# Second attention and start of the feed-forward: new places for the activation transposes, the gate/up steps run beside attention, and the last tile's quantisation

A Trainium2 kernel in Tile, reviewed for correctness before it was run.

## The reference

~~~python
import numpy as np
import jax
import jax.numpy as jnp
def _softmax(x, axis=-1):
    return jax.nn.softmax(x, axis=axis)
def _gelu(x):
    return jax.nn.gelu(x, approximate=True)
def _silu(x):
    return jax.nn.silu(x)
def _sigmoid(x):
    return jax.nn.sigmoid(x)
def _layernorm(x, axis=-1, eps=1e-05):
    m = jnp.mean(x, axis=axis, keepdims=True)
    v = jnp.var(x, axis=axis, keepdims=True)
    return (x - m) / jnp.sqrt(v + eps)
def _scatter_add(tgt, idx, src, axis=0):
    return tgt.at[idx].add(src)
def _segment_sum(src, seg, n):
    return jax.ops.segment_sum(src, seg, n)
kernel_name = 'mk_perceiver_d1_seqx_r4_2cb2ee'
def setup_inputs(seed: int=0):
    np.random.seed(seed)
    _w = jnp.asarray
    def _rec_inputs():
        import jax
        import jax.numpy as jnp
        _rk = jax.random.key(seed)
        x = 7.22e-05 + 1 * jax.random.normal(jax.random.fold_in(_rk, 1), (16, 64, 1024), jnp.float32)
        _lenS = 64 - jax.random.randint(jax.random.fold_in(_rk, 7), (16,), 0, max(1, 64 // 4) + 1, jnp.int32)
        _lenS2 = 1024 - jax.random.randint(jax.random.fold_in(_rk, 8), (16,), 0, max(1, 1024 // 4) + 1, jnp.int32)
        _ctx_4096P = jax.random.normal(jax.random.fold_in(_rk, 11), (16, 16, 1024), jnp.float32)
        _ctx_4096c = jax.random.dirichlet(jax.random.fold_in(_rk, 511), 0.3 * jnp.ones((16,), jnp.float32), (16, 1024))
        _ctx_4096t = jnp.einsum('bsk,bkd->bsd', _ctx_4096c, _ctx_4096P)
        _ctx_4096t = _ctx_4096t * jax.lax.rsqrt(jnp.mean(jnp.square(_ctx_4096t)) + 1e-12) * 0.953939
        ctx_4096 = 4.13588e-05 + 0.999923 * (_ctx_4096t + 0.3 * jax.random.normal(jax.random.fold_in(_rk, 611), (16, 1024, 1024), jnp.float32))
        return (x, ctx_4096)
    x, ctx_4096 = _rec_inputs()
    def _L0_xattn_setup():
        import jax, jax.numpy as jnp
        import numpy as np
        DIM = 1024
        NUM_HEADS = 32
        NUM_KV_HEADS = 8
        HEAD_DIM = DIM // NUM_HEADS
        KV_DIM = DIM // (NUM_HEADS // NUM_KV_HEADS)
        B, S = (1, 512)
        key = jax.random.key(seed)
        ks = jax.random.split(key, 7)
        w_scale = DIM ** (-0.5)
        return {'query': jax.random.normal(ks[0], (B, S, DIM), jnp.float32), 'key': jax.random.normal(ks[1], (B, S, DIM), jnp.float32), 'value': jax.random.normal(ks[2], (B, S, DIM), jnp.float32), 'Wq': jax.random.normal(ks[3], (DIM, DIM), jnp.float32) * w_scale, 'Wk': jax.random.normal(ks[4], (DIM, KV_DIM), jnp.float32) * w_scale, 'Wv': jax.random.normal(ks[5], (DIM, KV_DIM), jnp.float32) * w_scale, 'Wo': jax.random.normal(ks[6], (DIM, DIM), jnp.float32) * w_scale}
    _L0_xattn_all = _L0_xattn_setup()
    _L0_xattn_in = {k: v for k, v in _L0_xattn_all.items() if k in ('Wq', 'Wk', 'Wv', 'Wo')}
    del _L0_xattn_all
    def _L0_attn_setup():
        import jax, jax.numpy as jnp
        import numpy as np
        EMBED = 1024
        H = 32
        KV = 8
        D = EMBED // H
        REP = H // KV
        def _rope(t, cos, sin):
            t = t.reshape(*t.shape[:-1], 2, D // 2)
            t1, t2 = (t[..., 0, :], t[..., 1, :])
            return jnp.concatenate([t1 * cos - t2 * sin, t1 * sin + t2 * cos], axis=-1)
        key = jax.random.key(seed)
        ks = jax.random.split(key, 7)
        B, S = (1, 512)
        x = jax.random.normal(ks[0], (B, S, EMBED), dtype=jnp.float32)
        wq = jax.random.normal(ks[1], (EMBED, EMBED), dtype=jnp.float32) * 0.02
        bq = jax.random.normal(ks[2], (EMBED,), dtype=jnp.float32) * 0.02
        wk = jax.random.normal(ks[3], (EMBED, KV * D), dtype=jnp.float32) * 0.02
        bk = jax.random.normal(ks[4], (KV * D,), dtype=jnp.float32) * 0.02
        wv = jax.random.normal(ks[5], (EMBED, KV * D), dtype=jnp.float32) * 0.02
        bv = jax.random.normal(ks[6], (KV * D,), dtype=jnp.float32) * 0.02
        return {'x': x, 'wq': wq, 'bq': bq, 'wk': wk, 'bk': bk, 'wv': wv, 'bv': bv}
    _L0_attn_all = _L0_attn_setup()
    _L0_attn_in = {k: v for k, v in _L0_attn_all.items() if k in ('wq', 'bq', 'wk', 'bk', 'wv', 'bv')}
    del _L0_attn_all
    def _L0_ffn_setup():
        import jax, jax.numpy as jnp
        import numpy as np
        import math
        SQRT7 = math.sqrt(7.0)
        EPS = 1e-05
        def int4_quant(x):
            beta = jnp.mean(jnp.abs(x), axis=-1, keepdims=True)
            x_q = jnp.clip(jnp.round(x * SQRT7 / (beta + EPS)), -8, 7)
            return x_q * (beta * SQRT7) / SQRT7
        def int8_quant(x):
            gamma = jnp.max(jnp.abs(x), axis=-1, keepdims=True)
            x_q = jnp.clip(jnp.round(x * 127.0 / (gamma + EPS)), -128, 127)
            return x_q * gamma / 127.0
        def bitlinear(x, w, scale):
            w_mean = jnp.mean(jnp.abs(w))
            w_q = jnp.clip(jnp.round(w / (w_mean + EPS)), -1.0, 1.0)
            w_eff = w_q * w_mean * scale
            return jnp.einsum('...i,oi->...o', x, w_eff)
        key = jax.random.key(seed)
        ks = jax.random.split(key, 4)
        H, I = (1024, 2752)
        B, S = (2, 512)
        x = jax.random.normal(ks[0], (B, S, H), dtype=jnp.float32)
        w_gate = jax.random.uniform(ks[1], (I, H), jnp.float32, -1.0, 1.0) / np.sqrt(H)
        w_up = jax.random.uniform(ks[2], (I, H), jnp.float32, -1.0, 1.0) / np.sqrt(H)
        w_down = jax.random.uniform(ks[3], (H, I), jnp.float32, -1.0, 1.0) / np.sqrt(I)
        ones = jnp.ones((1,), jnp.float32)
        return {'x': x, 'w_gate': w_gate, 'w_up': w_up, 'w_down': w_down, 's_gate': ones, 's_up': ones, 's_down': ones}
    _L0_ffn_all = _L0_ffn_setup()
    _L0_ffn_in = {k: v for k, v in _L0_ffn_all.items() if k in ('w_gate', 'w_up', 'w_down', 's_gate', 's_up', 's_down')}
    del _L0_ffn_all
    return {'x': x, 'ctx_4096': ctx_4096, 'L0_xattn_Wq': _L0_xattn_in['Wq'], 'L0_xattn_Wk': _L0_xattn_in['Wk'], 'L0_xattn_Wv': _L0_xattn_in['Wv'], 'L0_xattn_Wo': _L0_xattn_in['Wo'], 'L0_attn_wq': _L0_attn_in['wq'], 'L0_attn_bq': _L0_attn_in['bq'], 'L0_attn_wk': _L0_attn_in['wk'], 'L0_attn_bk': _L0_attn_in['bk'], 'L0_attn_wv': _L0_attn_in['wv'], 'L0_attn_bv': _L0_attn_in['bv'], 'L0_ffn_w_gate': _L0_ffn_in['w_gate'], 'L0_ffn_w_up': _L0_ffn_in['w_up'], 'L0_ffn_w_down': _L0_ffn_in['w_down'], 'L0_ffn_s_gate': _L0_ffn_in['s_gate'], 'L0_ffn_s_up': _L0_ffn_in['s_up'], 'L0_ffn_s_down': _L0_ffn_in['s_down']}
def reference(x, ctx_4096, L0_xattn_Wq, L0_xattn_Wk, L0_xattn_Wv, L0_xattn_Wo, L0_attn_wq, L0_attn_bq, L0_attn_wk, L0_attn_bk, L0_attn_wv, L0_attn_bv, L0_ffn_w_gate, L0_ffn_w_up, L0_ffn_w_down, L0_ffn_s_gate, L0_ffn_s_up, L0_ffn_s_down):
    import jax
    import jax.numpy as jnp
    def _L0_xattn_ref(query, key, value, Wq, Wk, Wv, Wo):
        import jax, jax.numpy as jnp
        import numpy as np
        DIM = 1024
        NUM_HEADS = 32
        NUM_KV_HEADS = 8
        HEAD_DIM = DIM // NUM_HEADS
        KV_DIM = DIM // (NUM_HEADS // NUM_KV_HEADS)
        B, S = (1, 512)
        b, sq, _ = query.shape
        _, sk, _ = key.shape
        rep = NUM_HEADS // NUM_KV_HEADS
        q = (query @ Wq).reshape(b, sq, NUM_HEADS, HEAD_DIM).transpose(0, 2, 1, 3)
        k = (key @ Wk).reshape(b, sk, NUM_KV_HEADS, HEAD_DIM).transpose(0, 2, 1, 3)
        v = (value @ Wv).reshape(b, sk, NUM_KV_HEADS, HEAD_DIM).transpose(0, 2, 1, 3)
        k = jnp.repeat(k, rep, axis=1)
        v = jnp.repeat(v, rep, axis=1)
        scale = HEAD_DIM ** (-0.5)
        scores = jnp.einsum('bhqd,bhkd->bhqk', q, k) * scale
        probs = jax.nn.softmax(scores, axis=-1)
        out = jnp.einsum('bhqk,bhkd->bhqd', probs, v)
        out = out.transpose(0, 2, 1, 3).reshape(b, sq, DIM)
        return out @ Wo
    def _L0_attn_ref(x, wq, bq, wk, bk, wv, bv):
        import jax, jax.numpy as jnp
        import numpy as np
        EMBED = 1024
        H = 32
        KV = 8
        D = EMBED // H
        REP = H // KV
        def _rope(t, cos, sin):
            t = t.reshape(*t.shape[:-1], 2, D // 2)
            t1, t2 = (t[..., 0, :], t[..., 1, :])
            return jnp.concatenate([t1 * cos - t2 * sin, t1 * sin + t2 * cos], axis=-1)
        B, S, E = x.shape
        xq = (x @ wq + bq).reshape(B, S, H, D)
        xk = (x @ wk + bk).reshape(B, S, KV, D)
        xv = (x @ wv + bv).reshape(B, S, KV, D)
        inv_freq = 1.0 / 10000.0 ** (jnp.arange(0, D, 2, dtype=jnp.float32) / D)
        ang = jnp.arange(S, dtype=jnp.float32)[:, None] * inv_freq[None, :]
        cos, sin = (jnp.cos(ang)[:, None, :], jnp.sin(ang)[:, None, :])
        q = _rope(xq, cos, sin)
        k = _rope(xk, cos, sin)
        k = jnp.repeat(k, REP, axis=2)
        v = jnp.repeat(xv, REP, axis=2)
        scores = jnp.einsum('bqhd,bkhd->bhqk', q, k) / jnp.sqrt(jnp.float32(D))
        probs = jax.nn.softmax(scores.astype(jnp.float32), axis=-1)
        out = jnp.einsum('bhqk,bkhd->bqhd', probs, v).reshape(B, S, E)
        return out
    def _L0_ffn_ref(x, w_gate, w_up, w_down, s_gate, s_up, s_down):
        import jax, jax.numpy as jnp
        import numpy as np
        import math
        SQRT7 = math.sqrt(7.0)
        EPS = 1e-05
        def int4_quant(x):
            beta = jnp.mean(jnp.abs(x), axis=-1, keepdims=True)
            x_q = jnp.clip(jnp.round(x * SQRT7 / (beta + EPS)), -8, 7)
            return x_q * (beta * SQRT7) / SQRT7
        def int8_quant(x):
            gamma = jnp.max(jnp.abs(x), axis=-1, keepdims=True)
            x_q = jnp.clip(jnp.round(x * 127.0 / (gamma + EPS)), -128, 127)
            return x_q * gamma / 127.0
        def bitlinear(x, w, scale):
            w_mean = jnp.mean(jnp.abs(w))
            w_q = jnp.clip(jnp.round(w / (w_mean + EPS)), -1.0, 1.0)
            w_eff = w_q * w_mean * scale
            return jnp.einsum('...i,oi->...o', x, w_eff)
        xq = int4_quant(x)
        gate = bitlinear(xq, w_gate, s_gate)
        up = bitlinear(xq, w_up, s_up)
        gate = jnp.square(jax.nn.relu(gate))
        inter = int8_quant(up * gate)
        return bitlinear(inter, w_down, s_down)
    x = x + _L0_xattn_ref(_layernorm(x, axis=-1), ctx_4096, ctx_4096, L0_xattn_Wq, L0_xattn_Wk, L0_xattn_Wv, L0_xattn_Wo)
    x = x + _L0_attn_ref(_layernorm(x, axis=-1), L0_attn_wq, L0_attn_bq, L0_attn_wk, L0_attn_bk, L0_attn_wv, L0_attn_bv)
    x = x + _L0_ffn_ref(_layernorm(x, axis=-1), L0_ffn_w_gate, L0_ffn_w_up, L0_ffn_w_down, L0_ffn_s_gate, L0_ffn_s_up, L0_ffn_s_down)
    return x
_drawn_inputs = setup_inputs
def setup_inputs(seed=0):
    import zlib
    import numpy as np
    out = dict(_drawn_inputs(seed))
    spreads = {}
    factors = {'L0_attn_bq': 3.548, 'L0_attn_bk': 4.228}
    for name, (base, spread) in spreads.items():
        noise = np.random.default_rng([zlib.crc32(name.encode()), seed]).standard_normal(out[name].shape)
        drawn = base * np.exp(spread * noise) if base else spread * noise
        out[name] = jnp.asarray(drawn.astype(out[name].dtype))
    for name, factor in factors.items():
        out[name] = (out[name] * factor).astype(out[name].dtype)
    return out
~~~

## The kernel before

This version passed the check below.

Parts that the change does not touch are left out, as marked.

~~~python
import math
from contextlib import ExitStack
import numpy as np
import concourse.bass as bass
import concourse.tile as tile
from concourse import bass_isa, mybir
from concourse.masks import make_identity
from concourse._compat import with_exitstack
F32 = mybir.dt.float32
BF = mybir.dt.bfloat16
F8 = mybir.dt.float8e4
AF = mybir.ActivationFunctionType
ALU = mybir.AluOpType
AX = mybir.AxisListType
PSUM = bass.MemoryType.PSUM
DRAM = bass.MemoryType.DRAM
P = 128
DIM = 1024
B = 16
NQ = 64
NK = 1024
NT = B * NQ // P
KC = DIM // P
HD = 32
KVD = 256
INTER = 2752
NCH = 8
CW = INTER // NCH
NIC = (INTER + P - 1) // P
LAST = INTER - (NIC - 1) * P
NW = INTER * DIM
EPS = 1e-5
SCALE = HD ** -0.5
SQRT7 = math.sqrt(7.0)
MAGIC = 12582912.0
ARENA = 201.125
# ... lines 37 to 58 left out
):
    nc = tc.nc
    const = ctx.enter_context(tc.tile_pool(name="const", bufs=1))
    small = ctx.enter_context(tc.tile_pool(name="small", bufs=6))
    arenap = ctx.enter_context(tc.tile_pool(name="arena", bufs=1))
    ps_t = ctx.enter_context(tc.tile_pool(name="ps_t", bufs=1, space=PSUM))
    ps_m = ctx.enter_context(tc.tile_pool(name="ps_m", bufs=1, space=PSUM))
    ps_w_closed = ExitStack()
    ps_w = ps_w_closed.enter_context(tc.tile_pool(name="ps_w", bufs=1, space=PSUM))
    turns = {"t": 0, "m": 0, "four": 0}
    def t_tile(shape, dtype, name, n=None):
        turns["t"] ^= 1
        n = turns["t"] if n is None else n
        return ps_t.tile(shape, dtype, tag=f"t{n}", name=name)
    def m_tile(name):
        turns["m"] ^= 1
        return ps_m.tile([P, 512], F32, tag=f"m{turns['m']}", name=name)
    def four_tile(name):
        turns["four"] = (turns["four"] + 1) % 4
        if turns["four"] < 2:
            return ps_m.tile([P, 512], F32, tag=f"m{turns['four']}", name=name)
        return t_tile([P, 512], F32, name, turns["four"] - 2)
    def bank(n, name):
        if n == 2:
            return t_tile([P, 512], F32, name, 1)
        return ps_m.tile([P, 512], F32, tag=f"m{n}", name=name)
    arena = arenap.tile([P, int(ARENA * 256)], F32, name="arena")
# ... lines 86 to 103 left out
    ident = const.tile([P, P], F32, name="ident")
    make_identity(nc, ident)
    ident_b = const.tile([P, P], BF, name="ident_b")
    neg_half = const.tile([P, 1], F32, name="neg_half")
    nc.gpsimd.memset(neg_half, -0.5)
    ones = const.tile([P, HD], F32, name="ones")
    nc.vector.memset(ones, 1.0)
    pick = const.tile([P, 2, HD], F32, name="pick")
# ... lines 112 to 114 left out
    minus = const.tile([P, P], BF, name="minus")
    nc.vector.memset(minus, -1.0)
    bq_sb = const.tile([P, 8], F32, name="bq_sb")
    bk_sb = const.tile([P, 2], F32, name="bk_sb")
    asum = const.tile([P, 3, 2 * NCH], F32, name="asum")
    tot = const.tile([P, 3], F32, name="tot")
    wmean = const.tile([P, 3], F32, name="wmean")
    inverse = const.tile([P, 3], F32, name="inverse")
    magic = const.tile([P, 2], F32, name="magic")
    for i, c in enumerate((MAGIC, -MAGIC)):
        nc.vector.memset(magic[:, i : i + 1], c)
    wscale = const.tile([P, 3], F32, name="wscale")
    beta = const.tile([P, NT], F32, name="beta")
    cgate = const.tile([P, NT], F32, name="cgate")
    cup = const.tile([P, NT], F32, name="cup")
    dram = ctx.enter_context(tc.tile_pool(name="dram", bufs=1, space=DRAM))
    ternary = [
        [dram.tile([P, INTER], F8, name=f"ternary{m}_{c}") for c in range(NCH)] for m in range(2)
    ]
    ternary_d = dram.tile([NCH, P, INTER], F8, name="ternary2")
    ternary.append([ternary_d[c] for c in range(NCH)])
    spilled = [dram.tile([P, DIM], F32, name=f"spilled{t}") for t in range(NT)]
    results = [dram.tile([P, DIM], F32, name=f"results{t}") for t in range(NT - 2)]
    tops2 = [dram.tile([2, 2048], F32, name=f"tops2_{i}") for i in range(2)]
    tops = [dram.tile([1, 1024], F32, name=f"tops{i}") for i in range(2)]
# ... lines 140 to 147 left out
    def layernorm_scale(src, name):
        stats = small.tile([P, 2, 6], F32, tag="stats", name=f"st_{name}")
        for i in range(2):
            nc.vector.bn_stats(stats[:, i, :], src[:, bass.ts(i, 512)])
        mv = small.tile([P, 2], F32, tag="mv", name=f"mv_{name}")
        nc.vector.bn_aggr(mv, stats.rearrange("p a b -> p (a b)"))
        ve = small.tile([P, 1], F32, tag="ve", name=f"ve_{name}")
        nc.vector.tensor_scalar_add(ve, mv[:, 1:2], EPS)
        rstd = small.tile([P, 1], F32, tag="rstd", name=f"rs_{name}")
# ... lines 157 to 182 left out
    def load(src):
        st = stream.next([KC, 512])
        nc.sync.dma_start(st, src)
        return st
    def load_queries(st, src, engine, pieces):
        n = 4 // pieces
        for i in range(pieces):
            engine.dma_start(st[:, i * n : (i + 1) * n], src[:, i * n : (i + 1) * n])
        return st
    def matmul_steps(out, lhsT, rhs, done, pieces=2):
        made = []
        def piece(i):
            if i == 0:
                made.append(out())
            for k in range(i * KC // pieces, (i + 1) * KC // pieces):
                nc.tensor.matmul(
                    made[0], lhsT=lhsT(k), rhs=rhs(k), start=(k == 0), stop=(k == KC - 1)
                )
            if i == pieces - 1:
                done(made[0])
        return [lambda i=i: piece(i) for i in range(pieces)]
    wkvs = place(96, [KC, 512])
    first = stream.next([KC, 512])
# ... lines 206 to 214 left out
    for t in range(NT // 2, NT):
        load_x(x1[t], t)
    for i, s in enumerate((sg, su, sd)):
        nc.sync.dma_start(wscale[:, i : i + 1], s.to_broadcast([P, 1]))
    nc.sync.dma_start(bq_sb, bq)
# ... lines 220 to 238 left out
    def query(half, g, r, xT):
        dst = early[half][:, :, g, :, r, :]
        return matmul_steps(
            lambda: m_tile(f"q_{half}_{g}_{r}"),
            lambda k: wqs[g][:, r, k, :],
            lambda k: xT[k // 4][:, k % 4, :],
# ... lines 245 to 251 left out
    def project(b):
# ... lines 253 to 255 left out
        def keys(h, g):
            return matmul_steps(
                lambda: m_tile(f"k_{b}_{h}_{g}"),
                lambda k: wkvs[:, k, bass.ts(g, P)],
                lambda k: ctx_halves[b, h][:, k, :],
                lambda ps: nc.scalar.copy(kT[:, g, bass.ts(h, 512)], ps),
            )
        def values(h, kt):
            ps = m_tile(f"v_{b}_{h}_{kt}")
            for k in range(KC):
                nc.tensor.matmul(
# ... lines 267 to 296 left out
    def project_fast(b):
# ... lines 298 to 308 left out
        def product(name, n, weights, what, done, first=True):
            def piece(i):
                if i == 0 and first:
                    held[n] = bank(n, f"{name}_{b}")
# ... lines 313 to 321 left out
                if i == 1:
                    done(held[n])
            return [lambda: piece(0), lambda: piece(1)]
        def values(h, kts, n):
            def piece(i):
                if i == 0:
                    held[n] = bank(n, f"v_{b}_{h}_{kts[0]}")
# ... lines 329 to 337 left out
                if i == 2 * len(kts) - 1:
# ... lines 339 to 341 left out
                    )
            return [lambda i=i: piece(i) for i in range(2 * len(kts))]
        def copy(out):
            return lambda ps: nc.scalar.copy(out, ps)
# ... lines 346 to 364 left out
        )
        steps = z5 + p1 + values(0, (0,), y_bank) + p2 + z6 + values(0, (1, 2), x_bank)
        steps += z7 + p3 + z4 + values(0, (3,), y_bank)
        steps += values(1, (0, 1), z_bank) + values(1, (2, 3), x_bank)
        return kT, v, steps
    def project_first(kT, v):
        keys = [m_tile(f"k_first_{g}") for g in range(2)]
        vs = [ps_w.tile([P, 2, 2, 256], F32, tag=f"w{h}", name=f"v_first_{h}") for h in range(2)]
        for k in range(KC):
# ... lines 374 to 394 left out
    HALF = INTER // 2
# ... lines 396 to 433 left out
    def in_parts(to, m):
        rest = small.tile([P, 32], F32, tag="rest")
# ... lines 436 to 440 left out
    class Unit:
# ... lines 442 to 444 left out
        def by_key(self, i):
            ws = [
                ps_w.tile([P, 2, 2, 256], F32, tag=f"w{h}", name=f"t_{self.n}_{i}_{h}")
# ... lines 448 to 471 left out
        def reduce(self):
            nc.vector.transpose(blocks, most)
            top = small.tile([P, HD], F32, tag="top", name=f"top_{self.n}")
# ... lines 475 to 533 left out
    def project_out(t, h):
        cols = bass.ts(h, 512)
        return matmul_steps(
            lambda: m_tile(f"wo_{t}_{h}"),
            lambda k: outputs[t][:, k // 4, k % 4, :],
            lambda k: wos[h][:, k, :],
            lambda ps: nc.vector.tensor_tensor(xs[t][:, cols], ps, xs[t][:, cols], ALU.add),
            pieces=4,
        )
    n2T = [[place(kb, [4, 512]) for kb in kbs] for kbs in ((136, 144), (48, 56))]
# ... lines 544 to 579 left out
    def project2(half, tile):
# ... lines 581 to 588 left out
        def values(tl):
# ... lines 590 to 598 left out
            nc.vector.tensor_tensor(v2[:, half * 4 + tl, :], ps[:, :KVD], bv_sb, ALU.add)
        steps = []
        kv_weight = lambda k, g: wkvs2[:, k, bass.ts(g, P)]
        for g in range(2):
            steps += chunk(f"k2_{g}", kT2[:, g, bs, :], kv_weight, g, bk_sb[:, g : g + 1])
        steps += [lambda tl=tl: values(tl) for tl in range(4)]
        for g in range(2):
            for r in range(4):
                n = g * 4 + r
                steps += chunk(
                    f"q2_{n}",
                    queries[g][:, bs, r, :],
# ... lines 611 to 613 left out
                )
        return steps
    class Tile2:
        def __init__(self, t, w):
            self.t, self.w = t, w
        def by_key(self):
# ... lines 620 to 640 left out
            self.top = small.tile([P, 2 * HD], F32, tag="top2", name=f"top2_{t}")
# ... lines 642 to 704 left out
        def finish(self):
# ... lines 706 to 712 left out
            rt = small.tile([P, 4, 4, 2], F32, tag="rt", name=f"rt_{t}")
# ... lines 714 to 741 left out
    def quantize(t):
# ... lines 743 to 745 left out
        rb = small.tile([P, 1], F32, tag="rb", name=f"rb_{t}")
# ... lines 747 to 766 left out
    def fetch(n):
        wbs[n] = []
        for i in range(2):
            q = wb_ring.next([KC, CW], F8)
            nc.sync.dma_start(q.rearrange("p k o -> p (k o)"), ternary[i][n % NCH])
            wbs[n].append(q)
    def gate_up(n, t, banks):
        c = n % NCH
        relu, prod = relu_ring.next([CW]), prod_ring.next([CW])
# ... lines 776 to 792 left out
    def quantize8(t):
        gamma = small.tile([P, 1], F32, tag="gamma", name=f"gamma_{t}")
        rg = small.tile([P, 1], F32, tag="rg", name=f"rg_{t}")
# ... lines 796 to 801 left out
        def rounded():
            q8[t] = q_ring.next([INTER], BF)
            nc.vector.tensor_scalar(q8[t], inter[t], MAGIC, MAGIC, ALU.add, ALU.subtract)
            co = small.tile([P, 1], F32, tag="co", name=f"co_{t}")
            nc.vector.tensor_scalar(co, gamma, 1.0 / 127.0, wscale[:, 2:3], ALU.mult, ALU.mult)
            cos_down[t] = co
        return [magnitude, scale, rounded]
    def fetch_down():
        wd_rows = ternary_d.rearrange("c p f -> (c p f)").rearrange("(i h) -> i h", h=DIM)
        nc.gpsimd.memset(wds[NIC - 1][LAST:], 0.0)
# ... lines 812 to 817 left out
    def transpose8(t):
        def piece(c0):
            if c0 == 0:
                qTs[t] = qT_ring.next([NIC, P], BF)
# ... lines 822 to 831 left out
            if full < n:
                nc.scalar.copy(qT[:LAST, NIC - 1, :], tp[:LAST, full, :])
        return [lambda c0=c0: piece(c0) for c0 in range(0, NIC, 8)]
    def down(t, h, inside=None):
        cols = bass.ts(h, 512)
        ps = m_tile(f"d_{t}_{h}")
        for c in range(NIC):
            nc.tensor.matmul(
# ... lines 840 to 849 left out
        )
        nc.sync.dma_start(out[bass.ts(t, P), cols], xs[t][:, cols])
    fillers = []
    def fill(n=1):
        for _ in range(n):
            if fillers:
                fillers.pop(0)()
    with tc.manual_schedule():
        kT, v, key_steps, value_steps = project(0)
        project_first(kT, v)
        norms = [layernorm(n1s[t], x1[t], f"n1_{t}") for t in range(NT)]
        for t in range(NT + 1):
            if t < NT:
                norms[t][0]()
            if t:
                norms[t - 1][1]()
        for i in range(2):
            load_piece(i)
        for t in range(NT // 2):
            key_steps[1][t]()
            transpose1(t)
        unit, last = Unit(0, kT, v), None
        for half in range(2):
            for g in range(2):
                for r in range(4):
                    for step in query(half, g, r, n1T[half]):
                        step()
                    if half == 0 and g == 1:
                        transpose1(4 + r)
                    if half == 1 and r % 2 == 0:
                        unit.by_key(2 * g + r // 2)
                    treat_piece()
                    if half == 1 and g == 1 and r == 2:
                        unit.reduce()
            for t in (2, 3) if half == 0 else ():
                nc.sync.dma_start(spilled[t], place(4 * t, [DIM]))
        unit.spread()
        load_context(1, 0)
        for t in range(4, NT):
            nc.sync.dma_start(spilled[t], place(4 * t, [DIM]))
        fillers += value_steps[1]
        tiles = [(kT, v)]
        for n in range(2 * B):
            b = n // 2
            if n % 2 == 0:
                fill(len(fillers))
                if b == 0:
                    load_context(1, 1)
                    kT, v, key_steps, value_steps = project(1)
                    for h in range(2):
                        for step in key_steps[h] + value_steps[h]:
                            fillers += [step, lambda: None]
                elif b + 1 < B:
                    kT, v, steps = project_fast(b + 1)
                    fillers += steps
                if b + 1 < B:
                    tiles.append((kT, v))
                else:
                    for t in range(4):
                        load_x(xs[t], t)
                    for h in range(2):
                        for t in (4, 5):
                            fillers += project_out(t, h)
                    for t in (0, 1):
                        for h in range(2):
                            fillers += project_out(t, h)
            following = Unit(n + 1, *tiles[(n + 1) // 2]) if n + 1 < 2 * B else None
            for i in range(4):
                if following:
                    following.by_key(i)
                    if i == 3:
                        following.reduce()
                if following and i == 3:
                    following.spread()
                if n == 8 and i < 2:
                    (thresholds, thresholds_end)[i]()
                if i == 2 and n == 2 * B - 3:
                    wos.append(load(wo[0]))
                if i == 1 and n == 2 * B - 2:
                    nc.sync.dma_start(wkvs2, wkv2)
                fast, odd = 1 <= b < B - 1, n % 2
                if not odd and fast:
                    if i == 2:
                        load_context(b + 1, 1)
                if odd and b + 2 < B:
                    if i == 1:
                        begin_chain(b + 2)
                    if i == 2:
                        load_context(b + 2, 0)
                        begin_pair(b + 2)
                if n == 1 and i == 1:
                    weight_sums()
                t = n // 4 - 1
                if n % 4 == 0 and 0 <= t < NT - 2:
                    if i == 2:
                        nc.sync.dma_start(results[t], place(4 * (t % 2), [DIM]))
                    if i == 3:
                        nc.sync.dma_start(place(4 * (t % 2), [DIM]), spilled[t + 2])
                if n == 2 * B - 3 and i == 2:
                    for t in (4, 5, 0, 1, 2, 3):
                        nc.sync.dma_start(outputs[t].rearrange("p g r c -> p (g r c)"), results[t])
                fill(2)
                if i == 0 and not odd and fast:
                    add_to_chain(b + 1, 0, 0)
                if i < 3 and (n < 8 or i % 2 == 0 and (n, i) != (8, 0) or odd and i == 1):
                    treat_piece()
                held_back = not odd and fast
                if i in (1, 2) and following:
                    unit.exponentials(2 * i - 2)
                    if i == 1 or not held_back:
                        unit.sums(2 * i - 2)
                if i == 1 and not odd and fast:
                    add_to_pair(b + 1)
                if i == 1 and not following:
                    unit.exponentials(1)
                    unit.sums(1)
                fill(1 if i == 0 and fast else 2)
                if n < 8 and i == 0:
                    treat_piece()
                if i == 2 and held_back:
                    add_to_chain(b + 1, 0, 1)
                    unit.sums(1)
                    unit.sums(2)
                if i == 1 and odd and b + 2 < B:
                    add_to_chain(b + 2, 1, 1)
                if last and i == 0:
                    last.values((2, 3))
                    last.finish()
                if i == 0 and not following:
                    unit.exponentials(0)
                    unit.sums(0)
                if i in (1, 2) and following:
                    unit.exponentials(2 * i - 1)
                    if i == 2 or not held_back:
                        unit.sums(2 * i - 1)
                while later:
                    later.pop(0)()
                if last and i == 1:
                    last.quotients()
                if i == 1 and not following:
                    for e in (2, 3):
                        unit.exponentials(e)
                        unit.sums(e)
                if i == 2:
                    unit.values((0, 1))
                if i == 3 and not following:
                    unit.values((2, 3))
            if n == 2 * B - 4:
                for t in (4, 5):
                    load_x(xs[t], t)
            if n == 2 * B - 3:
                wos.append(load(wo[1]))
            if n == 2 * B - 2:
                for t in (6, 7):
                    load_x(xs[t], t)
            last, unit = unit, following
        fill(len(fillers))
        for t in (2, 3):
            for h in range(2):
                fillers += project_out(t, h)
                if t == 2:
                    fillers += [lambda h=h: norm2(h)]
            fillers += [lambda t=t: (transpose2(t - 2, m_tile), norm2(t))]
        fill(9)
        last.finish()
        last.quotients()
        fill(len(fillers))
        for h in range(2):
            fillers += project_out(6, h)
        fillers += [lambda: transpose2(2, m_tile)]
        for h in range(2):
            fillers += project_out(7, h)
        fill(len(fillers))
        transpose2(3, m_tile)
        nc.sync.dma_start(rope_sb, rope)
        nc.sync.dma_start(bv_sb, bv.to_broadcast([P, KVD]))
        for g in range(2):
            wqs2.append(load_queries(stream.next([4, KC, P]), wq2[g], nc.sync, 1))
        for n, step in enumerate(project2(0, m_tile)):
            step()
            if n % 2 == 1 and n < 8:
                norm2(4 + n // 2)
            if n % 2 == 1 and 2 < n < 10:
                transpose2(4 + n // 2 - 1, tt_tile)
        fillers += project2(1, four_tile)
        ps_w_closed.close()
        ps_w2 = ps_w_closed.enter_context(tc.tile_pool(name="ps_w2", bufs=1, space=PSUM))
        w = ps_w2.tile([P, 4, 512], F32, name="w2")
        fill(2)
        two, last = None, None
        for t in range(NT + 1):
            two, last = (Tile2(t, w) if t < NT else None), two
            late = t >= NT // 2
            if t == NT // 2 - 2:
                for n in range(2):
                    fetch(n)
            if t == NT // 2:
                fill(len(fillers))
                fetch(2)
                steps = [(n, tt) for n in range(NCH) for tt in range(NT // 2)]
                steps[:12] = [s for s in steps[:12] if s[1] < 3] + [(n, 3) for n in range(3)]
                def beside(n, tt):
                    gate_up(n, tt, lambda i: four_tile(f"gu_{n}_{tt}_{i}"))
                    if tt == NT // 2 - 1:
                        fetch(n + 3)
                fillers += [lambda s=s: beside(*s) for s in steps]
            if t > 1:
                transpose3(t - 2)
            if t == NT // 2:
                fill(2)
            pieces = quantize(t - 1) if last and two else []
            def piece():
                if pieces:
                    pieces.pop(0)()
            if two:
                two.by_key()
            if last:
                last.subtract()
            fill()
            if last:
                last.exponentials()
            if two:
                two.maxima(0)
            fill()
            if last:
                last.values()
            if two:
                two.maxima(1)
            fill()
            if last:
                last.finish()
            if two:
                two.row()
            for n in range(4):
                if n == 3 and not late and two:
                    break
                fill()
                piece()
            while pieces:
                piece()
        fill(len(fillers))
        pieces = quantize(NT - 1)
        pieces[0]()
        pieces[2:] = [lambda two=pieces[2:]: [piece() for piece in two]]
        steps = [(n, t) for n in range(NCH, 2 * NCH) for t in range(NT // 2, NT)]
        steps[:12] = [s for s in steps[:12] if s[1] < NT - 1] + [s for s in steps[:12] if s[1] == NT - 1]
        beside = {9 + 2 * i: step for i, step in enumerate(sum(map(quantize8, range(4)), []))}
        beside[0] = lambda: (pieces[1](), fetch_down())
        beside[2] = pieces[2]
        beside[6] = lambda: transpose3(NT - 1)
        for t in range(2):
            for i, step in enumerate(transpose8(t)):
                beside[14 + 8 * t + 2 * i] = step
            beside[20 + 8 * t] = lambda t=t: (down(t, 0), down(t, 1))
        more = None
        for i, (n, t) in enumerate(steps):
            if i == 2:
                ps_w_closed.close()
                more = ctx.enter_context(tc.tile_pool(name="ps_g", bufs=4, space=PSUM))
            if more:
                gate_up(n, t, lambda j: more.tile([P, 512], F32, tag="g", name=f"g_{n}_{t}_{j}"))
            else:
                gate_up(n, t, lambda j: m_tile(f"gu_{n}_{t}_{j}"))
            if i in beside:
                beside[i]()
            if t == NT - 1 and n + 3 < 2 * NCH:
                fetch(n + 3)
        for step in transpose8(2):
            step()
        for t in range(2, NT):
            if t + 2 < NT:
                for step in quantize8(t + 2):
                    step()
            down(t, 0)
            following = transpose8(t + 1) if t + 1 < NT else []
            for step in following[:2]:
                step()
            down(t, 1, following[2] if following else None)
def _rope_constants():
    inv = np.float32(1.0) / np.float32(10000.0) ** (
        np.arange(0, HD, 2, dtype=np.float32) / np.float32(HD)
    )
    ang = np.arange(NQ, dtype=np.float32)[:, None] * inv.astype(np.float32)[None, :]
    rows = np.arange(P) % (HD // 2)
    sign = np.where(np.arange(P) % HD < HD // 2, -1.0, 1.0).astype(np.float32)
    cos, sin = np.cos(ang).astype(np.float32), np.sin(ang).astype(np.float32)
    return np.concatenate([cos.T[rows], sin.T[rows] * sign[:, None]], axis=1)
def _query_weights(w):
    return w.reshape(KC, P, 2, 4, 4, HD).transpose(2, 1, 4, 0, 3, 5).reshape(2, P, 4, KC, P)
def _kv_weights(wk, wv):
    return np.concatenate([wk, wv], axis=1).reshape(KC, P, 512).transpose(1, 0, 2)
def _up_weights(w):
    return w.reshape(NCH, CW, KC, P).transpose(0, 3, 2, 1)
def kernel(**inputs):
    import concourse.bacc as bacc
    from concourse.bass_utils import run_bass_kernel_spmd
    a = {k: np.asarray(v) for k, v in inputs.items()}
    arrays = {
        "x": a["x"].reshape(B * NQ, DIM),
        "ctxT": a["ctx_4096"].reshape(B, 2, 512, KC, P).transpose(0, 1, 4, 3, 2),
        "wq": _query_weights(a["L0_xattn_Wq"]),
        "wkv": _kv_weights(a["L0_xattn_Wk"], a["L0_xattn_Wv"]),
        "wo": a["L0_xattn_Wo"]
        .reshape(2, 4, 4, HD, 2, 512)
        .transpose(4, 1, 3, 0, 2, 5)
        .reshape(2, P, 8, 512),
        "wq2": _query_weights(a["L0_attn_wq"]),
        "wkv2": _kv_weights(a["L0_attn_wk"], a["L0_attn_wv"]),
        "bq": a["L0_attn_bq"].reshape(2, 4, 4, HD).transpose(1, 3, 0, 2).reshape(P, 8),
        "bk": a["L0_attn_bk"].reshape(2, P).T,
        "bv": a["L0_attn_bv"].reshape(1, KVD),
        "wg": _up_weights(a["L0_ffn_w_gate"]),
        "wu": _up_weights(a["L0_ffn_w_up"]),
        "wd": a["L0_ffn_w_down"].T,
        "sg": a["L0_ffn_s_gate"].reshape(1, 1),
        "su": a["L0_ffn_s_up"].reshape(1, 1),
        "sd": a["L0_ffn_s_down"].reshape(1, 1),
        "rope": _rope_constants(),
    }
    arrays = {f"in_{k}": np.ascontiguousarray(v) for k, v in arrays.items()}
    nc = bacc.Bacc("TRN2", target_bir_lowering=False, num_devices=1)
    args = [
        nc.dram_tensor(k, v.shape, mybir.dt.from_np(v.dtype), kind="ExternalInput").ap()
        for k, v in arrays.items()
    ]
    args.append(nc.dram_tensor("out_0", (B * NQ, DIM), F32, kind="ExternalOutput").ap())
    with tile.TileContext(nc) as tc:
        kernel_body(tc, *args)
    r = run_bass_kernel_spmd(nc, [arrays], core_ids=[0])
    return r.results[0]["out_0"].reshape(B, NQ, DIM)
~~~

## The change

The change spreads tensor-engine and vector-engine work more evenly where the second attention overlaps the first half of the feed-forward. In the loop, each tile's transpose of its int4-quantised activations moves from the head of the trip to its middle, so that the PE does not wait there for the previous trip's quantisation. The first twelve gate/up steps are regrouped by tile to follow the later transposes. After the loop, the last tile's quantisation runs in four pieces beside the first gate/up steps, and the first two of those steps rotate over four PSUM banks instead of two.

~~~diff
--- before.py
+++ after.py
@@ -1046,16 +1046,16 @@
             if t == NT // 2:
                 fill(len(fillers))
                 fetch(2)
                 steps = [(n, tt) for n in range(NCH) for tt in range(NT // 2)]
-                steps[:12] = [s for s in steps[:12] if s[1] < 3] + [(n, 3) for n in range(3)]
+                steps[:12] = [
+                    (n, tt) for tiles in ((0, 1), (2,), (3,)) for n in range(3) for tt in tiles
+                ]
                 def beside(n, tt):
                     gate_up(n, tt, lambda i: four_tile(f"gu_{n}_{tt}_{i}"))
                     if tt == NT // 2 - 1:
                         fetch(n + 3)
                 fillers += [lambda s=s: beside(*s) for s in steps]
-            if t > 1:
-                transpose3(t - 2)
             if t == NT // 2:
                 fill(2)
             pieces = quantize(t - 1) if last and two else []
             def piece():
@@ -1070,8 +1070,10 @@
                 last.exponentials()
             if two:
                 two.maxima(0)
             fill()
+            if t > 1:
+                transpose3(t - 2)
             if last:
                 last.values()
             if two:
                 two.maxima(1)
@@ -1088,16 +1090,15 @@
             while pieces:
                 piece()
         fill(len(fillers))
         pieces = quantize(NT - 1)
-        pieces[0]()
-        pieces[2:] = [lambda two=pieces[2:]: [piece() for piece in two]]
         steps = [(n, t) for n in range(NCH, 2 * NCH) for t in range(NT // 2, NT)]
         steps[:12] = [s for s in steps[:12] if s[1] < NT - 1] + [s for s in steps[:12] if s[1] == NT - 1]
         beside = {9 + 2 * i: step for i, step in enumerate(sum(map(quantize8, range(4)), []))}
-        beside[0] = lambda: (pieces[1](), fetch_down())
-        beside[2] = pieces[2]
-        beside[6] = lambda: transpose3(NT - 1)
+        beside[0] = fetch_down
+        for i, piece in enumerate(pieces):
+            beside[(1, 2, 4, 5)[i]] = piece
+        beside[8] = lambda: transpose3(NT - 1)
         for t in range(2):
             for i, step in enumerate(transpose8(t)):
                 beside[14 + 8 * t + 2 * i] = step
             beside[20 + 8 * t] = lambda t=t: (down(t, 0), down(t, 1))
@@ -1108,9 +1109,9 @@
                 more = ctx.enter_context(tc.tile_pool(name="ps_g", bufs=4, space=PSUM))
             if more:
                 gate_up(n, t, lambda j: more.tile([P, 512], F32, tag="g", name=f"g_{n}_{t}_{j}"))
             else:
-                gate_up(n, t, lambda j: m_tile(f"gu_{n}_{t}_{j}"))
+                gate_up(n, t, lambda j: four_tile(f"gu_{n}_{t}_{j}"))
             if i in beside:
                 beside[i]()
             if t == NT - 1 and n + 3 < 2 * NCH:
                 fetch(n + 3)
~~~

## The check

The check is the build for the chip, then a run in the instruction-level simulator with its race detector on. The run must end, and the outputs must be finite and agree with the reference within bounds. The ways it can end:

A. it passes
B. a data race: two accesses to the same memory (SBUF, PSUM or DRAM) that nothing orders, a PSUM bank conflict among them
C. a semaphore race: a wait that different increments can meet, or an increment or clear that is not ordered with a wait and can change what the wait sees
D. deadlock or hang: instructions wait on each other for ever, whether the build finds the cycle, the simulator stops, or the run times out
E. NaN or inf turns up in an output or on the way
F. wrong values: finite, but they differ from the reference by more than the check allows
G. a read of memory that was never written or still holds another tile's data, or an access out of bounds
H. the build refuses the kernel: no space, an operand or instruction that the hardware rules do not allow, or a check of the builder such as low-precision accumulation
I. the chip stops the program with an error

## The review, before the run

**Order of `transpose3(tt)` and `gate_up(n, tt)`, by count.** This is the riskiest place. `gate_up(n, tt)` multiplies the transposed quantised activations of tile `tt`, and `transpose3(tt)` produces them. Tile derives its waits from program order, so a read issued before its write takes whatever the bytes held. The later write then merely waits for that read.

The new first twelve steps are (0,0) (0,1) (1,0) (1,1) (2,0) (2,1) (0,2) (1,2) (2,2) (0,3) (1,3) (2,3).

Trip t = 4:
- `fill(2)` issues (0,0) and (0,1). Tiles 0 and 1 were transposed in trips 2 and 3, so these are safe.
- The fill after `last.subtract()` issues (1,0), and the fill after `two.maxima(0)` issues (1,1).
- `transpose3(2)` follows.
- The fill after `two.maxima(1)` issues (2,0).
- `late` is true, so `for n in range(4)` never breaks. Its four fills issue (2,1), (0,2), (1,2) and (2,2). Tile 2 is read only after its transpose, so this is safe.
- That makes 2 + 3 + 4 = 9 steps.

Trip t = 5:
- The first fill issues step 9, which is (0,3).
- The second fill issues step 10, which is (1,3).
- Only then comes `transpose3(t - 2)`, which is `transpose3(3)`.

Two gate/up steps therefore read tile 3's transposed activations before anything has written them. In the old version `transpose3(3)` headed trip 5, ahead of both fills. The regrouping protects tile 2 but leaves tile 3 two fills too early. Step (2,3) comes after the transpose and is correct.

**What the early read finds.** The body of `transpose3` and the placement of its output are not shown. Neighbouring buffers are fixed `place(...)` views of one `arena` tile, so a check on tile ownership would not fire.
- The weights are `F8`, so the moving and stationary operands are narrow types. Much of what earlier phases left in the arena is fp32.
- The low half of an fp32 word read as bf16 has a nearly random exponent. About 1 in 256 such halves is inf or NaN, and many others overflow when the gate is squared. Read as fp8, the rate is higher still.
- A token's 1024 inputs would almost surely include one. Bytes never written are NaN in the simulator.
- Chunks 0 and 1 of tile 3's `inter` are spoiled. Where a spoiled value is inf or very large, the row maximum `gamma` then spreads it over its row.
- If the previous occupant was a finite narrow type, the result is finite and wrong. If the buffer is created inside `transpose3`, the build stops on a missing entry.

**Tiles 4 to 6.** Their transposes run in trips 6 to 8, and their gate/up steps start after the loop. Safe.

**Tile 7.** The first nine later steps use tiles 4 to 6. `beside[8]` runs after step 8, and tile 7 is first used at step 9. The pieces at 1, 2, 4 and 5 precede the transpose. Safe.

**Keys of `beside`.** 0, 1, 2, 4, 5 and 8 do not meet 9, 11, … 31 or the even keys from 14. The old code's `two=pieces[2:]` implies four pieces, matching the four indices.

**`fetch_down` against the last quantisation.** The first two pieces used to run before `fetch_down`; now all four run after it. If `wds` shared arena bytes with their inputs, data would be lost. The placement is hidden, so this is a second, smaller doubt.

**PSUM.** `four_tile` uses tags m0, m1, t0 and t1, each `[P, 512]` F32, which is one full 2 KiB bank. The pools are open at that point, and tile releases order reuse. `ps_g` opens only after `ps_w_closed.close()`. Safe.

**Weight ring.** `fetch(n + 3)` still follows (n,3), and (n,3) is still the last reader of chunk n among tiles 0 to 3. Safe.

**Semaphores and races.** All waits are generated, and the wrong order is itself fully ordered. Neither a race nor a deadlock is expected.

Least trusted: the two fills ahead of `transpose3(t - 2)` at t = 5.

A 4%, B 2%, C 1%, D 2%, E 51%, F 24%, G 6%, H 9%, I 1%
Forecast: E.

## The result

The version produced NaN or inf.

~~~text
NonfiniteError: the PE array's copy of I-8276's weights has 3034 nan elements, 18.51806640625%
~~~

## The repair

A later version passed the same check. Against the failing version:

~~~diff
--- before.py
+++ after.py
@@ -1060,36 +1060,38 @@
             pieces = quantize(t - 1) if last and two else []
             def piece():
                 if pieces:
                     pieces.pop(0)()
             if two:
                 two.by_key()
             if last:
                 last.subtract()
             fill()
+            if t == NT // 2 + 1:
+                transpose3(t - 2)
             if last:
                 last.exponentials()
             if two:
                 two.maxima(0)
             fill()
-            if t > 1:
+            if t > 1 and t != NT // 2 + 1:
                 transpose3(t - 2)
             if last:
                 last.values()
             if two:
                 two.maxima(1)
             fill()
             if last:
                 last.finish()
             if two:
                 two.row()
             for n in range(4):
-                if n == 3 and not late and two:
+                if n == 3 and two and t <= NT // 2:
                     break
                 fill()
                 piece()
             while pieces:
                 piece()
         fill(len(fillers))
         pieces = quantize(NT - 1)
         steps = [(n, t) for n in range(NCH, 2 * NCH) for t in range(NT // 2, NT)]
         steps[:12] = [s for s in steps[:12] if s[1] < NT - 1] + [s for s in steps[:12] if s[1] == NT - 1]
~~~

## Which parts matter

Each of these was run through the same check:

- only the part of the repair at lines 1069 to 1069 (from `if last:`) of the failing version: produced NaN or inf, as before
- only the part of the repair at lines 1074 to 1074 (from `if t > 1:`) of the failing version: produced NaN or inf, as before
- only the part of the repair at lines 1086 to 1086 (from `if n == 3 and not late and two:`) of the failing version: produced NaN or inf, as before
- the repair without its part at lines 1069 to 1069 (from `if last:`) of the failing version: produced NaN or inf, as before
- the repair without its part at lines 1074 to 1074 (from `if t > 1:`) of the failing version: passed the check
- the repair without its part at lines 1086 to 1086 (from `if n == 3 and not late and two:`) of the failing version: produced NaN or inf, as before

## Why

**The fault.** Two regrouped gate/up steps read tile 3's transposed activations before `transpose3(3)` has written them. The cause is the new place of `if t > 1: transpose3(t - 2)`, after two `fill()` calls of the trip, combined with the number of fills in trip 4.

The first twelve fillers are, by index: 0 (0,0), 1 (0,1), 2 (1,0), 3 (1,1), 4 (2,0), 5 (2,1), 6 (0,2), 7 (1,2), 8 (2,2), 9 (0,3), 10 (1,3), 11 (2,3).

In trip t = 4, `fill(2)` takes 0 and 1. The fills after `last.subtract()` and `two.maxima(0)` take 2 and 3. `transpose3(2)` follows. The fill after `two.maxima(1)` takes 4. `late` is true, so the closing loop does not break and takes 5 to 8. That is nine steps.

In trip t = 5 the first fill takes 9, (0,3), and the second takes 10, (1,3). Only then does `transpose3(3)` run. Step 11 comes after it and is in order. The version before the change called `transpose3(t - 2)` at the head of the trip, ahead of both fills.

**The message.** `relu_ring.next([CW])` gives results with tokens on partitions and 344 columns, so the stationary operand should be a 128 × 128 block of transposed activations. 3034 of 16384 is exactly the printed 18.51806640625%. "Weights" here thus fits the stationary operand, not the ternary weights. The count is not a multiple of 128, so the bad elements are not simply a set of whole rows or of whole columns. That fits leftover bytes read raw.

**The repair.** Two parts cure the fault together.
- Line 1086: `t <= NT // 2` makes trip 4 break at n = 3, so it issues 2 + 3 + 3 = 8 steps, indices 0 to 7. The first fill of trip 5 then takes 8, (2,2).
- Line 1069: `transpose3(3)` moves between the first and second fill of trip 5. Index 9, (0,3), now follows it.

This restores write before read; it does not merely silence the check. The margin is zero: one more fill earlier would bring the fault back (not run as such, but leaving out 1086 has that effect).

**The runs agree with the count.**
- Only 1086: trip 5 takes 8, then 9, then transposes. One step is still early, and it fails.
- Only 1069, or the repair without 1086: the first fill of trip 5 is still 9, ahead of the early call. Both fail.
- Only 1074, or the repair without 1069: the guard `t != NT // 2 + 1` removes the only call for tile 3. Both fail.
- The repair without 1074: `transpose3(3)` runs twice, and the version passes. So 1074 only drops a duplicate call.

The four pieces beside the later steps, `beside[0] = fetch_down`, `beside[8]` and `four_tile` stand unchanged in the passing version and play no part.

**Not settled.** The bodies of `transpose3` and `gate_up` are left out. What occupied the buffer, in what dtype, and why the share is 18.5% cannot be told. Less than 100% NaN argues against a wholly unwritten block. The message does not say which step I-8276 belongs to.

## On a chip

By the code, yes: nothing puts the transpose before the two reads, so a chip would multiply stale bytes and give wrong or non-finite gate and up values for tile 3 in chunks 0 and 1. The share and kind of bad values would depend on the bytes left there. This was not run on a chip.

## The review in hindsight

The review named the fault and the letter. The step that decided it was counting the fills of trip 4, "That makes 2 + 3 + 4 = 9 steps", including the remark that `late` keeps the closing loop from breaking. From there "The first fill issues step 9, which is (0,3)" follows, with `transpose3(3)` two fills later. The runs confirm both halves of that count, since the passing repair needs the fill count and the call's place together.

One estimate in the account of where the NaN comes from does not explain the printed count, though its conclusion, that a bad value would turn up, held. "About 1 in 256 such halves is inf or NaN" gives roughly 32 elements in a 128 × 128 block if half its elements are low halves of fp32 words. The tool counted 3034. Its remark that fp8 would give a higher rate would raise the share, but no number was worked out and the dtype is not shown. The path through `gamma` to whole rows was also not needed, because the run stopped at a stationary operand.

The second doubt, `fetch_down` ahead of the last quantisation, is closed by the repair, which keeps that order and passes.

## What to carry to other kernels

When work is issued from a queue of closures, moving a producer call or reordering the queue needs a count of pops per trip, to show that each consumer's index falls after its producer. Count every trip whose number of pops depends on a flag such as `late`. Generated waits keep the order in which the code issues instructions, so a read issued before its write stays a stale read. Two edits that depend on each other, here the call's place and the fill count, have to be checked together: either one alone still failed.
